# A change to a kernel

A Trainium2 kernel in raw Bass. Each change is traced through the code before it is run; then its result is given, and at the end why.

## The inputs

From the reference program:

~~~python
kernel_name = 'mk_dlrm_tower_d1_rec_r8_cd48e0'
~~~

The reference program's inputs, by name, type and shape:

~~~text
r_dense_features: float32 [512, 128]
ids: int32 [512, 26]
tbl_0: float32 [12500, 128]
tbl_1: float32 [125000, 128]
tbl_2: float32 [1250, 128]
tbl_3: float32 [1000, 128]
tbl_4: float32 [1250, 128]
tbl_5: float32 [12500, 128]
tbl_6: float32 [1000, 128]
tbl_7: float32 [1000, 128]
tbl_8: float32 [12500, 128]
tbl_9: float32 [1250, 128]
tbl_10: float32 [1250, 128]
tbl_11: float32 [12500, 128]
tbl_12: float32 [1250, 128]
tbl_13: float32 [1000, 128]
tbl_14: float32 [1000, 128]
tbl_15: float32 [1000, 128]
tbl_16: float32 [1250, 128]
tbl_17: float32 [1000, 128]
tbl_18: float32 [12500, 128]
tbl_19: float32 [12500, 128]
tbl_20: float32 [1250, 128]
tbl_21: float32 [12500, 128]
tbl_22: float32 [1250, 128]
tbl_23: float32 [12500, 128]
tbl_24: float32 [1000, 128]
tbl_25: float32 [1250, 128]
W_top1: float32 [607, 512]
b_top1: float32 [512]
W_top2: float32 [512, 256]
b_top2: float32 [256]
W_top3: float32 [256, 1]
~~~

## The kernel

This version passes the check below.

~~~python
from contextlib import ExitStack
import concourse.bass as bass
import numpy as np
from concourse import mybir
ALU = mybir.AluOpType
ACT = mybir.ActivationFunctionType
F32 = mybir.dt.float32
BF16 = mybir.dt.bfloat16
F16 = mybir.dt.float16
I32 = mybir.dt.int32
U32 = mybir.dt.uint32
P = 128
D = 128
BATCH = 512
TILES = BATCH // P
N_TABLES = 26
HOT_TABLES = [3, 6, 7, 13, 14, 15, 17, 24]
N_HOT = len(HOT_TABLES)
MIXED = N_HOT - 1
MIXED_FROM = 2
GATHERED = [HOT_TABLES[MIXED]] + [t for t in range(N_TABLES) if t not in HOT_TABLES]
N_GATHERED = len(GATHERED)
SLOTS = N_TABLES + 1
FIRST_GATHERED = 1 + MIXED
SLOT_FEATURE = [0] + [1 + t for t in HOT_TABLES[:MIXED]] + [1 + t for t in GATHERED]
HOT_ROWS = 1000
HOT_CHUNKS = 8
HOT_PARTS = HOT_ROWS // HOT_CHUNKS
HALF_TABLE = HOT_CHUNKS * D // 2
SIDE = SLOTS - 1
QUADS = 4
QUAD = 32
GROUPS = P // QUADS
UNITS = 2
UNIT_GROUPS = GROUPS // UNITS
LAST = TILES - 1
def pair_blocks():
    blocks, first = [], 0
    while first < SIDE:
        end = min(SIDE, first + P // (SIDE - first))
        blocks.append((first, end))
        first = end
    return blocks
BLOCKS = pair_blocks()
CHUNKS = len(BLOCKS)
BLOCK_ROWS = [(end - first) * (SIDE - first) for first, end in BLOCKS]
H1, H2 = 512, 256
WARM_UP = 11
H1_TILES, H2_TILES = H1 // P, H2 // P
SET = 4
SET_OF = [(i, min(i + SET, N_GATHERED)) for i in range(0, N_GATHERED, SET)]
SETS = len(SET_OF)
ORDER = [
    ("hot", 0), ("hot", 1), ("turn", 0, 0), ("hot", 2), ("turn", 0, 1), ("hot", 3), ("turn", 0, 2), ("hot", 4),
    ("turn", 0, 3), ("turn", 0, 4), ("hot", 5), ("turn", 1, 0), ("turn", 1, 1), ("turn", 1, 2), ("hot", 6),
    ("turn", 1, 3), ("turn", 1, 4), ("gram", 0, 0), ("gram", 0, 1), ("gram", 1, 0), ("gram", 1, 1),
    ("turn", 2, 0), ("turn", 2, 1), ("hot", 7), ("dense", 0), ("turn", 2, 2), ("mlp1", 0), ("turn", 2, 3),
    ("mlp2", 0), ("turn", 2, 4), ("dense", 1), ("gram", 2, 0), ("gram", 2, 1), ("mlp1", 1), ("turn", 3, 0),
    ("turn", 3, 1), ("mlp2", 1), ("dense", 2), ("turn", 3, 2), ("mlp1", 2), ("turn", 3, 3), ("turn", 3, 4),
    ("dense", 3), ("mlp3", 0), ("gram", 3, 0), ("gram", 3, 1), ("mlp2", 2), ("mlp1", 3), ("mlp2", 3),
    ("mlp3", 1),
]
def hot_from(i):
    return MIXED_FROM * P if i == MIXED else 0
def tables_of(t, q):
    first, end = SET_OF[q]
    return (max(first, 1), end) if t >= MIXED_FROM else (first, end)
def dve_turns(at):
    return at > SETS and at % 2 == 1
def pair_row(a, b):
    a, b = min(a, b), max(a, b)
    return D + a * (SLOTS - 1) - a * (a - 1) // 2 + (b - a - 1)
def build(nc, dense_t, ids, hot_ids, tables, hot_tables, w1_pairs, w1_dense, w2, w3, b1, b2, ident, hot_row, y):
    with ExitStack() as ctx:
        def sb(name, shape, dt):
            return ctx.enter_context(nc.sbuf_tensor(name, shape, dt))
        def psum(name, shape, dt=F32):
            return ctx.enter_context(nc.psum_tensor(name, shape, dt))
        def sem(name):
            return ctx.enter_context(nc.semaphore(name))
        vec = sb("vec", [P, BATCH, SLOTS], F32)
        rows = sb("rows", [P, 2, N_GATHERED, D], F32)
        ids_sb = sb("ids_sb", [P, TILES, N_GATHERED], I32)
        hot_ids_sb = sb("hot_ids_sb", [HOT_PARTS, 2, BATCH], I32)
        hot_ids_f = sb("hot_ids_f", [HOT_PARTS, 2, BATCH], F16)
        one_hot = sb("one_hot", [HOT_PARTS, 2, HOT_CHUNKS, BATCH], BF16)
        table = sb("table", [HOT_PARTS, 3, HOT_CHUNKS * D], F32)
        rest1 = sb("rest1", [HOT_PARTS, 2, HOT_CHUNKS * D], F32)
        rest2 = sb("rest2", [HOT_PARTS, 2, HOT_CHUNKS * D], F32)
        gram_sb = sb("gram_sb", [SIDE, 2, SIDE, P], F32)
        pair = sb("pair", [P, 2, CHUNKS, P], F32)
        warm = sb("warm", [P, BATCH], BF16)
        dense_sb = sb("dense_sb", [P, BATCH], F32)
        w1p = sb("w1p", [P, CHUNKS, H1], F32)
        w1d = sb("w1d", [P, 2, H1], F32)
        w1s = w1d[:, 0, :]
        w2_sb = sb("w2_sb", [P, H1_TILES, H2], F32)
        small = sb("small", [P, H2_TILES + H1_TILES + H2_TILES], F32)
        w3_sb = small[:, 0:H2_TILES]
        b1_sb = small[:, H2_TILES:H2_TILES + H1_TILES]
        b2_sb = small[:, H2_TILES + H1_TILES:]
        ident_sb = sb("ident_sb", [P, P], F32)
        hot_row_sb = sb("hot_row_sb", [P, HOT_CHUNKS], F32)
        h1_sb = sb("h1_sb", [P, 2, H1_TILES, P], F32)
        h2_sb = sb("h2_sb", [P, H2_TILES, 2, P], F32)
        y_sb = sb("y_sb", [1, BATCH], F32)
        turn_ps = psum("turn_ps", [P, 2, 512])
        hot_ps = psum("hot_ps", [P, 2, BATCH])
        gram_ps = psum("gram_ps", [P, 2, 512])
        h1_ps = psum("h1_ps", [P, 2, 512])
        ids_in = sem("ids_in")
        hot_ids_in = [sem(f"hot_ids_in{i}") for i in range(N_HOT)]
        table_in = [sem(f"table_in{i}") for i in range(N_HOT)]
        hot_row_in = sem("hot_row_in")
        ident_in = sem("ident_in")
        dense_in = sem("dense_in")
        w1d_in = sem("w1d_in")
        w1p_in = sem("w1p_in")
        pairs_in = [[sem(f"pairs_in{t}_{c}") for c in range(CHUNKS)] for t in range(TILES)]
        mlp_in = sem("mlp_in")
        rows_in = [[sem(f"rows_in{t}_{q}") for q in range(SETS)] for t in range(TILES)]
        warm_set = sem("warm_set")
        dense_set = sem("dense_set")
        w1_summed = sem("w1_summed")
        ids_cast = sem("ids_cast")
        hot_ready = sem("hot_ready")
        rest1_ready = sem("rest1_ready")
        rest2_ready = sem("rest2_ready")
        hot_done = sem("hot_done")
        hot_out = sem("hot_out")
        turn_done = sem("turn_done")
        act_turned = sem("act_turned")
        dve_turned = sem("dve_turned")
        gram_done = sem("gram_done")
        act_pairs = sem("act_pairs")
        dve_pairs = sem("dve_pairs")
        h1_low_done = sem("h1_low_done")
        h1_high_done = sem("h1_high_done")
        act_h1 = sem("act_h1")
        dve_h1 = sem("dve_h1")
        h2_low_done = sem("h2_low_done")
        h2_high_done = sem("h2_high_done")
        act_h2 = sem("act_h2")
        dve_h2 = sem("dve_h2")
        mlp3_done = sem("mlp3_done")
        y_set = sem("y_set")
        y_stored = sem("y_stored")
        def sample_slots(t):
            return vec[:, t * P:(t + 1) * P, :].rearrange("d (j g) s -> d j g s", j=QUADS)
        def h1_tile(m):
            return h1_ps[:, m // 2, (m % 2) * P:(m % 2 + 1) * P]
        def h2_tile(m):
            return hot_ps[:, m, 0:P]
        y_row = hot_ps[0:1, 0, P:3 * P]
        def gram_slot(t, u):
            return (t * UNITS + u) % 2
        def turned(engine, n, of=None):
            if of is None or not dve_turns(of):
                engine.wait_ge(act_turned, sum(not dve_turns(i) for i in range(n)))
            if of is None or dve_turns(of):
                if any(dve_turns(i) for i in range(n)):
                    engine.wait_ge(dve_turned, sum(dve_turns(i) for i in range(n)))
        def turn_copy(copy, t, q):
            first, end = tables_of(t, q)
            return copy(vec[:, t * P:(t + 1) * P, FIRST_GATHERED + first:FIRST_GATHERED + end],
                        turn_ps[:, (t * SETS + q) % 2, 0:(end - first) * P].rearrange("d (n b) -> d b n", b=P))
        def pairs_moved(engine, t):
            for c in range(CHUNKS):
                engine.wait_ge(pairs_in[t][c], 16)
        def gram_copy(copy, t, u, j):
            src = gram_ps[QUAD * j:QUAD * j + SIDE, gram_slot(t, u), 0:UNIT_GROUPS * SIDE]
            at = j * GROUPS + u * UNIT_GROUPS
            return copy(gram_sb[:, t % 2, :, at:at + UNIT_GROUPS], src.rearrange("f (g r) -> f r g", r=SIDE))
        block = ctx.enter_context(nc.Block())
        @block.sync
        def _(sp):
            sp.dma_start(ids_sb[:, :, :], ids).then_inc(ids_in, 16)
            for i in range(N_HOT):
                if i >= 2:
                    sp.wait_ge(ids_cast, i - 1)
                sp.dma_start(hot_ids_sb[:, i % 2, :], hot_ids[i].partition_broadcast(HOT_PARTS)
                             ).then_inc(hot_ids_in[i], 16)
                if i >= 3:
                    sp.wait_ge(hot_done, i - 2)
                    sp.wait_ge(rest1_ready, 2 * (i - 2))
                sp.dma_start(table[:, i % 3, :], hot_tables[i].rearrange("(p c) d -> p (c d)", c=HOT_CHUNKS)
                             ).then_inc(table_in[i], 16)
                if i == 0:
                    sp.dma_start(ident_sb[:, :], ident).then_inc(ident_in, 16)
                if i == 2:
                    sp.dma_start(dense_sb[:, :], dense_t).then_inc(dense_in, 16)
                    sp.dma_start(w1d[:, :, :], w1_dense).then_inc(w1d_in, 16)
                    sp.dma_start(w1p[:, :, :], w1_pairs).then_inc(w1p_in, 16)
                    sp.dma_start(w2_sb[:, :, :], w2.rearrange("(c p) m -> p c m", p=P)).then_inc(mlp_in, 16)
                    sp.dma_start(small[:, 0:H2_TILES], w3).then_inc(mlp_in, 16)
                    sp.dma_start(small[:, H2_TILES:H2_TILES + H1_TILES], b1).then_inc(mlp_in, 16)
                    sp.dma_start(small[:, H2_TILES + H1_TILES:], b2).then_inc(mlp_in, 16)
            for t in range(TILES):
                sp.wait_ge(act_pairs, UNITS * (t + 1))
                sp.wait_ge(dve_pairs, UNITS * (t + 1))
                if t >= 2:
                    sp.wait_ge(h1_high_done, t - 1)
                for c, (first, end) in enumerate(BLOCKS):
                    sp.dma_start(pair[0:BLOCK_ROWS[c], t % 2, c, :], gram_sb[first:end, t % 2, first:SIDE, :]
                                 ).then_inc(pairs_in[t][c], 16)
            sp.wait_ge(y_set, TILES // 2)
            sp.dma_start(y, y_sb[:, :]).then_inc(y_stored, 16)
            sp.wait_ge(y_stored, 16)
        @block.gpsimd
        def _(pool):
            pool.wait_ge(ids_in, 16)
            for t in range(TILES):
                for q in range(SETS):
                    first, end = tables_of(t, q)
                    if t >= 2:
                        pool.wait_ge(turn_done, (t - 2) * SETS + q + 1)
                    for n in range(first, end):
                        pool.indirect_dma_start(
                            rows[:, t % 2, n, :], None, tables[n],
                            bass.IndirectOffsetOnAxis(ids_sb[:, t, n:n + 1].bitcast(U32), 0),
                        ).then_inc(rows_in[t][q], 16)
        @block.tensor
        def _(pe):
            def hot(i):
                start = hot_from(i)
                pe.wait_ge(table_in[i], 16)
                if i >= 2:
                    pe.wait_ge(hot_out, i - 1)
                parts = [table[:, i % 3], rest1[:, i % 2], rest2[:, i % 2]]
                ready = [None, rest1_ready, rest2_ready]
                for n in range(3):
                    high = parts[n].bitcast(BF16).rearrange("p (c d h) -> p c d h", d=D, h=2)[:, :, :, 1]
                    for c in range(HOT_CHUNKS):
                        if n == 0:
                            pe.wait_ge(hot_ready, i * HOT_CHUNKS + c + 1)
                        elif c * D % HALF_TABLE == 0:
                            pe.wait_ge(ready[n], 2 * i + c * D // HALF_TABLE + 1)
                        mm = pe.matmul(hot_ps[:, i % 2, start:], high[:, c, :], one_hot[:, i % 2, c, start:],
                                       start=(n == 0 and c == 0), stop=(n == 2 and c == HOT_CHUNKS - 1))
                mm.then_inc(hot_done, 1)
            def turn(t, q):
                first, end = tables_of(t, q)
                at = t * SETS + q
                if at == 0:
                    pe.wait_ge(ident_in, 16)
                pe.wait_ge(rows_in[t][q], 16 * (end - first))
                if at >= 2:
                    turned(pe, at - 1, at - 2)
                for n in range(first, end):
                    mm = pe.transpose(turn_ps[:, at % 2, (n - first) * P:(n - first + 1) * P], rows[:, t % 2, n, :],
                                      ident_sb[:, :])
                mm.then_inc(turn_done, 1)
            def grams_read(n):
                pe.wait_ge(act_pairs, n)
                pe.wait_ge(dve_pairs, n)
            def gram(t, u):
                turned(pe, (t + 1) * SETS)
                if t == 0:
                    pe.wait_ge(hot_out, MIXED)
                    pe.wait_ge(dense_set, 1)
                else:
                    grams_read(UNITS * (t - 1) + u + 1)
                if t == MIXED_FROM:
                    pe.wait_ge(hot_out, N_HOT)
                of = sample_slots(t)
                for g in range(UNIT_GROUPS):
                    for j in range(QUADS):
                        own = of[:, j, u * UNIT_GROUPS + g, :]
                        mm = pe.matmul(gram_ps[QUAD * j:QUAD * j + SIDE, gram_slot(t, u), g * SIDE:(g + 1) * SIDE],
                                       own[:, 0:SIDE], own[:, 1:SLOTS], start=True, stop=True)
                mm.then_inc(gram_done, 1)
            def dense(t):
                if t == 0:
                    pe.wait_ge(w1_summed, 1)
                else:
                    pe.wait_ge(act_h1, t)
                    pe.wait_ge(dve_h1, t)
                for m in range(H1_TILES):
                    pe.matmul(h1_tile(m), w1s[:, m * P:(m + 1) * P], dense_sb[:, t * P:(t + 1) * P],
                              start=(m % 2 == 0), stop=False, skip_group_check=True)
            def mlp1(t):
                if t == 0:
                    pe.wait_ge(w1p_in, 16)
                def add(m, c):
                    k = BLOCK_ROWS[c]
                    return pe.matmul(h1_tile(m), w1p[0:k, c, m * P:(m + 1) * P], pair[0:k, t % 2, c, :],
                                     start=False, stop=(c == CHUNKS - 1), skip_group_check=True)
                for c in range(CHUNKS - 2):
                    pe.wait_ge(pairs_in[t][c], 16)
                    for m in range(H1_TILES):
                        add(m, c)
                pe.wait_ge(pairs_in[t][CHUNKS - 2], 16)
                pe.wait_ge(pairs_in[t][CHUNKS - 1], 16)
                for m in range(H1_TILES):
                    add(m, CHUNKS - 2)
                    mm = add(m, CHUNKS - 1)
                    if m == 1:
                        mm.then_inc(h1_low_done, 1)
                mm.then_inc(h1_high_done, 1)
            def mlp2(t):
                if t == 0:
                    pe.wait_ge(mlp_in, 64)
                else:
                    pe.wait_ge(act_h2, t)
                    pe.wait_ge(dve_h2, t)
                    if t >= 2:
                        pe.wait_ge(y_set, t // 2)
                def add(m, c):
                    return pe.matmul(h2_tile(m), w2_sb[:, c, m * P:(m + 1) * P],
                                     h1_sb[:, t % 2, c, :], start=(c == 0), stop=(c == H1_TILES - 1))
                pe.wait_ge(act_h1, t + 1)
                for c in (0, 1):
                    add(0, c)
                    add(1, c)
                pe.wait_ge(dve_h1, t + 1)
                add(0, 2)
                add(0, 3).then_inc(h2_low_done, 1)
                add(1, 2)
                add(1, 3).then_inc(h2_high_done, 1)
            def mlp3(p):
                def add(c):
                    return pe.matmul(y_row, w3_sb[:, c:c + 1], h2_sb[:, c, :, :],
                                     start=(c == 0), stop=(c == H2_TILES - 1))
                pe.wait_ge(act_h2, 2 * (p + 1))
                add(0)
                pe.wait_ge(dve_h2, 2 * (p + 1))
                add(1).then_inc(mlp3_done, 1)
            def keep(n, hots, t):
                pe.wait_ge(hot_out, hots)
                if t:
                    pe.wait_ge(dve_h2, t)
                for _ in range(n):
                    pe.matmul(hot_ps[:, 1, 0:256], warm[:, 0:P], warm[:, 0:256], start=True, stop=True)
            pe.wait_ge(warm_set, 1)
            for _ in range(WARM_UP):
                pe.matmul(hot_ps[:, 1, :], warm[:, 0:P], warm[:, :], start=True, stop=True)
            steps = {"hot": hot, "turn": turn, "gram": gram, "dense": dense, "keep": keep, "mlp1": mlp1,
                     "mlp2": mlp2, "mlp3": mlp3}
            for name, *args in ORDER:
                steps[name](*args)
        @block.scalar
        def _(act):
            act.dma_start(hot_row_sb[:, :], hot_row).then_inc(hot_row_in, 16)
            def hot(i):
                act.wait_ge(hot_done, i + 1)
                act.copy(vec[:, hot_from(i):, 1 + i], hot_ps[:, i % 2, hot_from(i):]).then_inc(hot_out, 1)
            def turn(t, q):
                at = t * SETS + q
                if not dve_turns(at):
                    act.wait_ge(turn_done, at + 1)
                    turn_copy(act.copy, t, q).then_inc(act_turned, 1)
            def gram(t, u):
                act.wait_ge(gram_done, t * UNITS + u + 1)
                if t >= 2:
                    pairs_moved(act, t - 2)
                for j in (0, 1):
                    last = gram_copy(act.copy, t, u, j)
                last.then_inc(act_pairs, 1)
            def mlp1(t):
                act.wait_ge(h1_low_done, t + 1)
                if t == 0:
                    act.wait_ge(mlp_in, 64)
                if t >= 2:
                    act.wait_ge(h2_high_done, t - 1)
                for m in (0, 1):
                    last = act.activation(h1_sb[:, t % 2, m, :], h1_tile(m), ACT.Relu, bias=b1_sb[:, m:m + 1])
                last.then_inc(act_h1, 1)
            def dense(t):
                pass
            def keep(n, hots, t):
                pass
            def mlp2(t):
                act.wait_ge(h2_low_done, t + 1)
                if t >= 2:
                    act.wait_ge(mlp3_done, t // 2)
                act.activation(h2_sb[:, 0, t % 2, :], h2_tile(0), ACT.Relu, bias=b2_sb[:, 0:1]).then_inc(act_h2, 1)
            def mlp3(p):
                act.wait_ge(mlp3_done, p + 1)
                act.copy(y_sb[:, 2 * p * P:2 * (p + 1) * P], y_row).then_inc(y_set, 1)
            steps = {"hot": hot, "turn": turn, "gram": gram, "dense": dense, "keep": keep, "mlp1": mlp1,
                     "mlp2": mlp2, "mlp3": mlp3}
            for name, *args in ORDER:
                steps[name](*args)
        @block.vector
        def _(dve):
            def prepare_hot(i):
                start = hot_from(i)
                if i == 0:
                    dve.wait_ge(hot_row_in, 16)
                dve.wait_ge(hot_ids_in[i], 16)
                if i >= 2:
                    dve.wait_ge(hot_done, i - 1)
                dve.tensor_copy(hot_ids_f[:, i % 2, start:], hot_ids_sb[:, i % 2, start:]).then_inc(ids_cast, 1)
                dve.wait_ge(ids_cast, i + 1)
                for c in range(HOT_CHUNKS):
                    dve.tensor_scalar(one_hot[:, i % 2, c, start:], hot_ids_f[:, i % 2, start:],
                                      hot_row_sb[0:HOT_PARTS, c:c + 1], None, ALU.is_equal).then_inc(hot_ready, 1)
                dve.wait_ge(table_in[i], 16)
                for h in range(2):
                    half = table[:, i % 3, h * HALF_TABLE:(h + 1) * HALF_TABLE]
                    dve.tensor_tensor(rest1[:, i % 2, h * HALF_TABLE:(h + 1) * HALF_TABLE], half, high_half(half),
                                      ALU.subtract).then_inc(rest1_ready, 1)
                for h in range(2):
                    dve.wait_ge(rest1_ready, 2 * i + h + 1)
                    half = rest1[:, i % 2, h * HALF_TABLE:(h + 1) * HALF_TABLE]
                    dve.tensor_tensor(rest2[:, i % 2, h * HALF_TABLE:(h + 1) * HALF_TABLE], half, high_half(half),
                                      ALU.subtract).then_inc(rest2_ready, 1)
            def high_half(x):
                return x.bitcast(BF16).rearrange("p (n h) -> p n h", h=2)[:, :, 1]
            def hot(i):
                if i + 2 < N_HOT:
                    prepare_hot(i + 2)
                if i == 1:
                    dve.wait_ge(dense_in, 16)
                    dve.tensor_copy(vec[:, :, 0], dense_sb[:, :]).then_inc(dense_set, 1)
                    dve.wait_ge(w1d_in, 16)
                    dve.tensor_tensor(w1s[:, :], w1d[:, 0, :], w1d[:, 1, :], ALU.add).then_inc(w1_summed, 1)
            def turn(t, q):
                at = t * SETS + q
                if dve_turns(at):
                    dve.wait_ge(turn_done, at + 1)
                    turn_copy(dve.tensor_copy, t, q).then_inc(dve_turned, 1)
            def gram(t, u):
                dve.wait_ge(gram_done, t * UNITS + u + 1)
                if t >= 2:
                    pairs_moved(dve, t - 2)
                for j in (2, 3):
                    last = gram_copy(dve.tensor_copy, t, u, j)
                last.then_inc(dve_pairs, 1)
            def mlp1(t):
                dve.wait_ge(h1_high_done, t + 1)
                if t == 0:
                    dve.wait_ge(mlp_in, 64)
                if t >= 2:
                    dve.wait_ge(h2_high_done, t - 1)
                for m in (2, 3):
                    last = dve.tensor_scalar(h1_sb[:, t % 2, m, :], h1_tile(m), b1_sb[:, m:m + 1], 0.0,
                                             ALU.add, ALU.max)
                last.then_inc(dve_h1, 1)
            def dense(t):
                pass
            def keep(n, hots, t):
                pass
            def mlp2(t):
                dve.wait_ge(h2_high_done, t + 1)
                if t >= 2:
                    dve.wait_ge(mlp3_done, t // 2)
                dve.tensor_scalar(h2_sb[:, 1, t % 2, :], h2_tile(1), b2_sb[:, 1:2], 0.0,
                                  ALU.add, ALU.max).then_inc(dve_h2, 1)
            def mlp3(p):
                pass
            dve.memset(warm[:, :], 0.0).then_inc(warm_set, 1)
            prepare_hot(0)
            prepare_hot(1)
            steps = {"hot": hot, "turn": turn, "gram": gram, "dense": dense, "keep": keep, "mlp1": mlp1,
                     "mlp2": mlp2, "mlp3": mlp3}
            for name, *args in ORDER:
                steps[name](*args)
def kernel(**inputs):
    import concourse.bacc as bacc
    from concourse.bass_utils import run_bass_kernel_spmd
    a = {k: np.asarray(v) for k, v in inputs.items()}
    w1 = a["W_top1"]
    w1_pairs = np.zeros((P, CHUNKS, H1), np.float32)
    for c, (first, end) in enumerate(BLOCKS):
        for left in range(first, end):
            for right in range(left, SIDE):
                w1_pairs[(left - first) * (SIDE - first) + right - first, c] = w1[
                    pair_row(SLOT_FEATURE[left], SLOT_FEATURE[right + 1])]
    ids = a["ids"].reshape(TILES, P, N_TABLES)
    arrays = {
        "dense_t": a["r_dense_features"].T,
        "ids": ids[:, :, GATHERED].transpose(1, 0, 2),
        "hot_ids": a["ids"][:, HOT_TABLES].T,
        "w1_pairs": w1_pairs,
        "w1_dense": np.stack([w1[0:D], w1[-D:]], axis=1),
        "w2": a["W_top2"],
        "w3": a["W_top3"].reshape(H2_TILES, P).T,
        "b1": a["b_top1"].reshape(H1_TILES, P).T,
        "b2": a["b_top2"].reshape(H2_TILES, P).T,
        "ident": np.eye(P, dtype=np.float32),
        "hot_row": np.arange(P * HOT_CHUNKS, dtype=np.float32).reshape(P, HOT_CHUNKS),
    }
    arrays |= {f"tbl_{t}": a[f"tbl_{t}"] for t in range(N_TABLES)}
    arrays = {k: np.ascontiguousarray(v) for k, v in arrays.items()}
    nc = bacc.Bacc("TRN2", target_bir_lowering=False, num_devices=1)
    aps = {k: nc.dram_tensor(k, v.shape, mybir.dt.from_np(v.dtype), kind="ExternalInput").ap()
           for k, v in arrays.items()}
    y = nc.dram_tensor("y", (BATCH, 1), F32, kind="ExternalOutput").ap()
    build(nc, aps["dense_t"], aps["ids"], aps["hot_ids"], [aps[f"tbl_{t}"] for t in GATHERED],
          [aps[f"tbl_{t}"] for t in HOT_TABLES], aps["w1_pairs"], aps["w1_dense"], aps["w2"], aps["w3"],
          aps["b1"], aps["b2"], aps["ident"], aps["hot_row"], y.rearrange("b o -> o b"))
    r = run_bass_kernel_spmd(nc, [arrays], core_ids=[0])
    return r.results[0]["y"]
~~~

## The check

Each version is built for the chip and then run in the instruction-level simulator with its race detector on. The run must end, and the outputs must be finite and agree with the reference within bounds. A version can fail by a data race, a semaphore race, a deadlock, NaN or inf, wrong values, a read of memory that it has not written, or a refusal by the build. The simulator fills memory that was never written with NaN and refuses most reads of bytes that still belong to an earlier tile.

## Change 1, to the kernel above

~~~diff
--- before.py
+++ after.py
@@ -57,8 +57,8 @@
     ("turn", 2, 0), ("turn", 2, 1), ("hot", 7), ("dense", 0), ("turn", 2, 2), ("mlp1", 0), ("turn", 2, 3),
     ("mlp2", 0), ("turn", 2, 4), ("dense", 1), ("gram", 2, 0), ("gram", 2, 1), ("mlp1", 1), ("turn", 3, 0),
     ("turn", 3, 1), ("mlp2", 1), ("dense", 2), ("turn", 3, 2), ("mlp1", 2), ("turn", 3, 3), ("turn", 3, 4),
-    ("dense", 3), ("mlp3", 0), ("gram", 3, 0), ("gram", 3, 1), ("mlp2", 2), ("mlp1", 3), ("mlp2", 3),
-    ("mlp3", 1),
+    ("keep", 8, 8, 2), ("gram", 3, 0), ("gram", 3, 1), ("mlp2", 2), ("dense", 3), ("mlp3", 0),
+    ("keep", 4, 8, 3), ("mlp1", 3), ("mlp2", 3), ("mlp3", 1),
 ]
 def hot_from(i):
     return MIXED_FROM * P if i == MIXED else 0
~~~

### Trace

1. The diff has one hunk, the tail of `ORDER`. It removes `("dense", 3), ("mlp3", 0)` from before `("gram", 3, 0)` and puts them after `("mlp2", 2)`. It adds `("keep", 8, 8, 2)` before the last grams and `("keep", 4, 8, 3)` before `("mlp1", 3)`. Touched, among others: `hot_ps` banks 0 and 1, the `h1_ps` banks, `h2_sb`, `y_sb`, `warm`, and the semaphores `hot_out`, `act_h2`, `dve_h2`, `act_h1`, `dve_h1`, `mlp3_done`, `y_set`. PE, ACT and DVE all walk the same list. No shapes change.

2. New PE tail after `turn(3,4)`: keep, gram(3,0), gram(3,1), mlp2(2), dense(3), mlp3(0), keep, mlp1(3), mlp2(3), mlp3(1). `"keep"` is in all three `steps` dictionaries. On ACT and DVE it is `pass`. The arguments (8, 8, 2) match `keep(n, hots, t)`.

3. Does the first keep have legal operands and written bytes? `warm` is BF16 [P, 512], written by `dve.memset(warm[:, :], 0.0).then_inc(warm_set, 1)`, and PE waits for `warm_set` before its warm-up. The output `hot_ps[:, 1, 0:256]` is 1 KiB of one 2 KiB bank, and both inputs are bf16 in SBUF. It is legal.

4. Does the first keep overwrite data still needed in bank 1? `hot_out >= 8` covers the ACT read of hot(7), which uses `i % 2` = 1. `h2_tile(1)` lies in bank 1 and is read only by DVE. `dve.wait_ge`-guarded mlp2(0) and mlp2(1) raise `dve_h2` to 2, and keep waits `pe.wait_ge(dve_h2, t)` with t = 2. So the last reader of bank 1 has finished. `h2_tile(0)` is in bank 0 and untouched. This is clean.

5. Can the waits of the first keep be met? hot(7) and mlp2(1) precede it in every list, and mlp2(1) on PE asks only for `act_h2` 1, `dve_h2` 1 and h1 counts of 2, because its `y_set` wait starts at t = 2. They can be met.

6. gram(3,0) and gram(3,1) on PE wait for `act_pairs`/`dve_pairs` 2*2+0+1 = 5 and 6, which gram(2,0) and gram(2,1) give. ACT and DVE then wait `pairs_moved(..., 1)`, whose DMAs need pair counts of 4 and no `h1_high_done`. They proceed without PE having run mlp3(0).

7. PE now reaches mlp2(2). It waits `act_h2` 2 and `dve_h2` 2, both met. Then, with t = 2, it runs `pe.wait_ge(y_set, t // 2)`, which is `y_set >= 1`. Who raises `y_set`? Only ACT: `act.copy(y_sb[...], y_row).then_inc(y_set, 1)` in mlp3(p). For p = 0 that comes after `act.wait_ge(mlp3_done, p + 1)`, so `mlp3_done >= 1`.

8. Who raises `mlp3_done`? Only PE: `add(1).then_inc(mlp3_done, 1)` in mlp3(p). In the old list mlp3(0) stood before mlp2(2). In the new list mlp3(0) stands two entries after mlp2(2) on the same PE stream. The engine's instruction stream is taken in order. The Trainium skill's tensor engine page allows only LDWEIGHTS to be pulled ahead of matmuls, with MATMULs in program order, so mlp3(0) cannot overtake the blocked wait. `mlp3_done` stays at 0.

9. Could another path break the cycle? ACT in its own mlp2(2) waits `h2_low_done >= 3`, which PE's mlp2(2) would give, and then `mlp3_done >= 1`. So ACT is stuck before mlp3(0) as well. DVE in mlp2(2) waits `h2_high_done >= 3` and is stuck too. SP ends at `sp.wait_ge(y_set, TILES // 2)`, `y_set >= 2`, never met. No increment outside the loop exists.

10. The remaining places lie behind the block. dense(3) waits `act_h1` 3 and `dve_h1` 3, given by mlp1(2). mlp1(2) on ACT waits `h2_high_done >= 1`, already met. The second keep wants `dve_h2` 3, which DVE's mlp2(2) would give, but that itself needs `mlp3_done`. None of these is reached by PE.

11. Is anything met before the block, such as a race? Entries up to `turn(3,4)` are unchanged. The only new accesses before mlp2(2) are the eight matmuls of step 4, ordered by `hot_out` and `dve_h2`. Moving dense(3) later leaves the h1 banks idle longer and adds no overlap.

12. Weighing: the cycle PE mlp2(2) → `y_set` → ACT mlp3(0) → `mlp3_done` → PE mlp3(0) is certain on every schedule, and nothing earlier is faulty. The forecast is a deadlock, with PE held at `y_set >= 1`.

Verdict before the run: it deadlocks (chance of passing: 2 in 100).

### Result

The version deadlocked.

~~~text
DeadlockException: Deadlock detected!
simulate(): machine quiescent with 5 timeline(s) still parked — deadlock:
  Core 0: ACT waits for PE, PE waits for ACT.
  Core 0: ACT is stuck at I-1608 (EventSemaphore, just before kernel.py:376): h2_low_done (Sem178) is 2 and must be >= 3. PE I-1451 (Matmult, kernel.py:309) would add 1, but comes 6 instructions after I-1444, where PE is stuck; 1 more instruction would add to it.
  Core 0: PE is stuck at I-1444 (EventSemaphore, just before kernel.py:309): y_set (Sem183) is 0 and must be >= 1. ACT I-1611 (TensorCopy, kernel.py:379) would add 1, but comes 2 instructions after I-1608, where ACT is stuck; 1 more instruction would add to it.
  Core 0: PL is stuck at I-1872 (EventSemaphore, just after kernel.py:218): barrier_Pool_Activation_PE_DVE_SP_gather (Sem96) is 0 and must be >= 4. ACT I-1863 (Drain, just after kernel.py:379) would add 1, but comes 10 instructions after I-1608, where ACT is stuck; 3 more instructions would add to it.
  Core 0: DVE is stuck at I-1849 (EventSemaphore, just before kernel.py:448): h2_high_done (Sem179) is 2 and must be >= 3. PE I-1453 (Matmult, kernel.py:309) would add 1, but comes 8 instructions after I-1444, where PE is stuck; 1 more instruction would add to it.
  Core 0: SP is stuck at I-120 (DMACopy, kernel.py:207): y_set (Sem183) is 0 and must be >= 2. ACT I-1611 (TensorCopy, kernel.py:379) would add 1, but comes 2 instructions after I-1608, where ACT is stuck; 1 more instruction would add to it.
~~~

## Trying a fix

Steps 7 to 9 found this fault. PE is stuck at I-1444 with y_set 0, needing 1. ACT is stuck at I-1608 with h2_low_done 2, needing 3, before I-1611 could raise y_set. The repair puts mlp3(0) ahead of mlp2(2) in the shared ORDER.

~~~diff
--- before.py
+++ after.py
@@ -58,5 +58,5 @@
     ("mlp2", 0), ("turn", 2, 4), ("dense", 1), ("gram", 2, 0), ("gram", 2, 1), ("mlp1", 1), ("turn", 3, 0),
     ("turn", 3, 1), ("mlp2", 1), ("dense", 2), ("turn", 3, 2), ("mlp1", 2), ("turn", 3, 3), ("turn", 3, 4),
-    ("keep", 8, 8, 2), ("gram", 3, 0), ("gram", 3, 1), ("mlp2", 2), ("dense", 3), ("mlp3", 0),
+    ("keep", 8, 8, 2), ("gram", 3, 0), ("gram", 3, 1), ("mlp3", 0), ("mlp2", 2), ("dense", 3),
     ("keep", 4, 8, 3), ("mlp1", 3), ("mlp2", 3), ("mlp3", 1),
 ]
~~~

mlp3(0) needs only act_h2 and dve_h2 at 2, both given by mlp2(1). It raises mlp3_done, ACT raises y_set, and mlp2(2) proceeds. The second keep gets dve_h2 3 from mlp2(2), so it writes bank 1 after that read; dense(3) still waits for both h1 counts. The accumulation left open by dense(3) lies in h1_ps, away from keep. A fault in that hidden tail is the small remaining risk. Chance of passing: 95 in 100.

The patched version passed the check.

The pass confirms that `mlp3(0)` ahead of `mlp2(2)` cures the cycle without a new race or deadlock, in the simulator only, since no chip ran the patched version. No wait was added or dropped. The patch keeps both `keep` entries and `("dense", 3)` after the last grams; it gives up only the placing of `mlp3(0)` after `mlp2(2)` and `dense(3)`.

## Why change 1 failed

The deciding rule comes from the code and the message: an increment that a wait needs must not depend on work behind that wait in the same stream. Before the change, `("mlp3", 0)` stood ahead of `("mlp2", 2)`, so the wait `pe.wait_ge(y_set, t // 2)` could be met.

A chip would hang as well: the Trainium skill's page on debugging hangs lists an unsatisfiable set of semaphore waits as a cause. Not run there.

The trace in hindsight. The forecast of a deadlock was right. Steps 7 and 8 decided it and hold, and step 9 named in advance that ACT, DVE and SP would wait, and for which counts. The message also shows Pool held, at the closing barrier, which needs ACT to get past its wait. The stop in PE's `mlp2(2)` bears out steps 5 and 6: PE passed the first keep and both last grams. The pass of the patched version, which keeps both `keep` entries and the late `("dense", 3)`, settles for the simulator the points of steps 3, 4 and 11, and shows that the waits named in step 10 can be met once the cycle is gone. The trace named no second fault, and the run showed none.

To carry over. When entries of an order list shared by several engines are moved, list for each moved entry the semaphores it raises, directly or through another engine, and those it waits for. Then check that no wait needs, to reach its count, an increment that depends on work behind that wait in the same stream, counting waits that begin only at a later trip such as `if t >= 2`.
